# A change to a kernel

A Trainium2 kernel in raw Bass. Each change is traced through the code before it is run; then its result is given, and at the end why.

## The inputs

From the reference program:

~~~python
kernel_name = 'mk_adj_preln_d1_adj_r2_b2a7dd'
_drawn_inputs = setup_inputs
def setup_inputs(seed: int=0):
    np.random.seed(seed)
    _w = jnp.asarray
    def _rec_inputs():
        import jax
        import jax.numpy as jnp
        _gk = jax.random.key(seed)
        x = 7.22e-05 + 1 * jax.random.normal(jax.random.fold_in(_gk, 1), (4096, 512), jnp.float32)
        _a = jax.random.bernoulli(jax.random.fold_in(_gk, 2), 0.00195312, (4096, 4096))
        _a = jnp.logical_or(_a, jnp.swapaxes(_a, -1, -2))
        _a = jnp.logical_or(_a, jnp.eye(4096, dtype=bool))
        _af = _a.astype(jnp.float32)
        adj = _af
        return (x, adj)
    x, adj = _rec_inputs()
    def _L0_gnn_setup():
        import jax, jax.numpy as jnp
        import numpy as np
        N = 4096
        D = 512
        key = jax.random.key(seed)
        ks = jax.random.split(key, 13)
        w_scale = 1.0 / np.sqrt(D)
        inp = {'query': jax.random.normal(ks[0], (N, D), dtype=jnp.float32), 'key': jax.random.normal(ks[1], (N, D), dtype=jnp.float32), 'value': jax.random.normal(ks[2], (N, D), dtype=jnp.float32), 'adj_matrix': jax.random.randint(ks[3], (N, N), 0, 2).astype(jnp.float32), 'Wq': jax.random.normal(ks[4], (D, D), dtype=jnp.float32) * w_scale, 'bq': jax.random.normal(ks[5], (D,), dtype=jnp.float32) * 0.01, 'Wk': jax.random.normal(ks[6], (D, D), dtype=jnp.float32) * w_scale, 'bk': jax.random.normal(ks[7], (D,), dtype=jnp.float32) * 0.01, 'Wv': jax.random.normal(ks[8], (D, D), dtype=jnp.float32) * w_scale, 'bv': jax.random.normal(ks[9], (D,), dtype=jnp.float32) * 0.01, 'Wm': jax.random.normal(ks[10], (D, D), dtype=jnp.float32) * w_scale, 'bm': jax.random.normal(ks[11], (D,), dtype=jnp.float32) * 0.01}
        return inp
    _L0_gnn_all = _L0_gnn_setup()
    _L0_gnn_in = {k: v for k, v in _L0_gnn_all.items() if k in ('key', 'value', 'Wq', 'bq', 'Wk', 'bk', 'Wv', 'bv', 'Wm', 'bm')}
    del _L0_gnn_all
    return {'x': x, 'adj': adj, 'L0_gnn_key': _L0_gnn_in['key'], 'L0_gnn_value': _L0_gnn_in['value'], 'L0_gnn_Wq': _L0_gnn_in['Wq'], 'L0_gnn_bq': _L0_gnn_in['bq'], 'L0_gnn_Wk': _L0_gnn_in['Wk'], 'L0_gnn_bk': _L0_gnn_in['bk'], 'L0_gnn_Wv': _L0_gnn_in['Wv'], 'L0_gnn_bv': _L0_gnn_in['bv'], 'L0_gnn_Wm': _L0_gnn_in['Wm'], 'L0_gnn_bm': _L0_gnn_in['bm']}
def setup_inputs(seed=0):
    import zlib
    import numpy as np
    out = dict(_drawn_inputs(seed))
    spreads = {}
    factors = {'L0_gnn_bq': 64.0, 'L0_gnn_bk': 64.0, 'L0_gnn_bv': 6.089, 'L0_gnn_bm': 5.69}
    for name, (base, spread) in spreads.items():
        noise = np.random.default_rng([zlib.crc32(name.encode()), seed]).standard_normal(out[name].shape)
        drawn = base * np.exp(spread * noise) if base else spread * noise
        out[name] = jnp.asarray(drawn.astype(out[name].dtype))
    for name, factor in factors.items():
        out[name] = (out[name] * factor).astype(out[name].dtype)
    return out
~~~

## The kernel

This version passes the check below. Parts that the changes do not touch are left out, as marked.

~~~python
import concourse.bass as bass
from concourse import mybir
from contextlib import ExitStack
def adjacency_attention(nc, x, adj, key, value, Wq, bq, Wk, bk, Wv, bv, Wm, bm, out):
    fp32 = mybir.dt.float32
    fp16 = mybir.dt.float16
    bf16 = mybir.dt.bfloat16
    i32 = mybir.dt.int32
    ALU = mybir.AluOpType
    ACT = mybir.ActivationFunctionType
    X = mybir.AxisListType.X
    ABSMAX = bass.bass_isa.ReduceOp.absmax
    P = 128
    N, D = x.shape
    M = key.shape[0]
    ND = D // P
    CW = 512
    CM = CW // P
    NC = M // CW
    NB = N // P
    STEPS = NB * NC
    PASS = 2 * NC
# ... lines 23 to 25 left out
    NPAIR = NC // 2
    ADJ_SLOTS = 2
    EPS = 1e-5
    ROOT = float(N) ** 0.5
    TOP = 8192.0
    PSCALE = 16384.0
    EXPONENT = 0x7F800000
    assert ROOT == 64.0 and NC == 8 and N % (2 * P) == 0 and M % CW == 0 and D == 4 * P
    ctx = ExitStack()
    with ctx:
        def sb(name, shape, dt=fp32):
            return ctx.enter_context(nc.sbuf_tensor(name, shape, dt))
        def sem(name):
            return ctx.enter_context(nc.semaphore(name))
        Kbuf = sb("Kbuf", [P, NC * 2048])
# ... lines 41 to 44 left out
        B_sb = sb("B_sb", [P, 2, ND, D], fp16)
# ... lines 46 to 48 left out
        xr = sb("xr", [P, D])
# ... lines 50 to 52 left out
        row = sb("row", [P, 2, D], fp16)
        drop = sb("drop", [P, CW])
# ... lines 55 to 72 stand in the diff
        smx = sb("smx", [P, 2, 2 * NPAIR + 2])
        psums = sb("psums", [P, 2, NPAIR])
# ... lines 75 to 83 stand in the diff
        Wq_sb, Wk_sb = weight(z0, 0), weight(z0, ND * D)
        Wv_sb = weight(z1, 0)
        Wm_sb = weight(B_sb[:, :, :, :].rearrange("p a k d -> p (a k d)").bitcast(fp32), 0)
        WmT = weight(z1, ND * D)
# ... lines 88 to 90 left out
        qrow = row[:, :, :].rearrange("p h d -> p (h d)").bitcast(fp32)
        wrow, once = W[1], M0[:, 0:1]
# ... lines 93 to 104 stand in the diff
            return FILLS[n] == "Wm^T"
        def reads(n, by_act):
# ... lines 107 to 123 stand in the diff
                return (xr, osb)[j - (M // P - 2)][:, :]
            return Vbuf[:, (j + 2) * D:(j + 2 + n) * D]
        def v_pair(j, half):
            at = (2 * j + half) * D
            return Vbuf[:, :].bitcast(fp16)[:, at:at + D]
# ... lines 129 to 135 left out
        k_in = [sem(f"k_in{g}") for g in range(NC)]
        v_in = [sem(f"v_in{g}") for g in range(len(V_PARTS))]
        x_in = sem("x_in")
        x2_in = sem("x2_in")
# ... lines 140 to 143 left out
        start_mm = sem("start_mm")
# ... lines 145 to 151 stand in the diff
        a_small, b_small = sem("a_small"), sem("b_small")
# ... lines 153 to 159 stand in the diff
        ounit_ready = sem("ounit_ready")
        v_hi = sem("v_hi")
        v_ready = sem("v_ready")
        v_scaled = sem("v_scaled")
# ... lines 164 to 177 left out
        q_small = sem("q_small")
# ... lines 179 to 196 left out
        outp_done = sem("outp_done")
# ... lines 198 to 205 stand in the diff
        class Step:
            def __init__(self, i, j):
# ... lines 208 to 223 left out
                self.p_before = PASS // 2 * i + (j - LAG_P) // 2
                self.v_turn = PASS // 2 * i + (j - LAG_V) // 2
# ... lines 226 to 232 stand in the diff
        LAST = LAG_V + 5
# ... lines 234 to 253 left out
        def _(sp):
# ... lines 255 to 277 left out
            def step(s):
# ... lines 279 to 298 left out
                if s.c == 4 and s.has_out:
# ... lines 300 to 304 left out
                    sp.dma_start_transpose(ho[:, :, :, :].rearrange("p h s n -> p (h s) n"), rows).then_inc(o_in, 16)
                if s.pc == 5 and s.has_prep:
                    wait(sp, q_split, s.b + 1)
                    sp.sem_inc(split_seen, 1)
                    wait(sp, scores_done, NC * s.b)
                    sp.sem_inc(slot_seen, 1)
                    sp.dma_start_transpose(qT[:, 1 - s.p, :, :, :].rearrange("p h s n -> p (h s) n"), rows).then_inc(q_in, 16)
                if s.c == 0 and s.has_out:
                    o = s.b - 2
                    wait(sp, stored, 16 * o)
                    sp.dma_start(xr[:, :], x[bass.ds(o * P, P), :]).then_inc(x2_in, 16)
                if s.pc == 6 and s.more_x:
                    wait(sp, q_split, s.b + 1)
                    sp.dma_start(xq[:, :], x[bass.ds((s.b + 2) * P, P), :]).then_inc(x_in, 16)
# ... lines 319 to 325 left out
        def _(pool):
            pool.memset(mhalf[:, :], -0.5)
# ... lines 328 to 334 stand in the diff
                               base=0, pattern=[[-1, P]], channel_multiplier=1).then_inc(ident_ready, 1)
            def rstd_of(n):
# ... lines 337 to 339 left out
                nc.gpsimd.tensor_tensor(rstd[:, 1:2], rstd[:, 0:1], mhalf[:, :], ALU.pow).then_inc(root_ready, 1)
                wait(pool, root_ready, n)
# ... lines 342 to 366 stand in the diff
                    wait(pool, x2_in, 16 * (s.b - 1))
                    nc.gpsimd.tensor_tensor(xr[:, :], xr[:, :], obias[:, :], ALU.add).then_inc(xr_ready, 1)
            run(pool, step)
        @block.tensor
        def _(pe):
# ... lines 372 to 397 left out
            def flat_max(what, part, cols):
                pe.wait_ge(part_max, TOPS[what])
                for c in range(cols):
# ... lines 401 to 409 stand in the diff
                before = last_in_bank(fill)
                if before is not None:
                    by_act = read_by_act(before)
                    pe.wait_ge(start_act if by_act else start_dve, reads(before, by_act))
                elif bank_of(fill) is S[1]:
                    pe.wait_ge(aside_read, 1)
                else:
                    pe.wait_ge(q_ready, 1)
                return bank_of(fill)
            def filled(last):
                nonlocal fill
                last.then_inc(start_mm, 1)
                fill += 1
            def round_a(k, parts):
                for s in parts:
                    last = nc.tensor.matmul(bank_of(s)[:, :], Wq_sb[:, k, s * P:(s + 1) * P], Wk_sb[:, k, :],
# ... lines 426 to 440 stand in the diff
                for k in range(ND):
                    ps = bank_of_next()
                    for s in range(ND):
# ... lines 444 to 450 stand in the diff
            def transpose_key(g):
                pe.wait_ge(k_in[g], 16)
                for s in range(ND):
                    ps = bank_of_next()
# ... lines 455 to 490 left out
            def step(s):
                if s.has_scores:
# ... lines 493 to 499 left out
                    for f in range(ND):
                        last = split_product(S[s.j % 2][:, :], [qT[:, s.p, h, f, :] for h in range(2)],
# ... lines 502 to 526 stand in the diff
                    if jw % NC == 0:
# ... lines 528 to 533 left out
                    for m in range(CM):
                        tile = (jw % NC) * CM + m
                        last = split_product(O[(jw // NC) % 2][:, :], [pT[:, jw % 2, h, m, :] for h in range(2)],
                                             [v_pair(tile, h) for h in range(2)],
                                             jw % NC == 0 and m == 0, jw % NC == NC - 1 and m == CM - 1)
# ... lines 539 to 545 stand in the diff
                    if s.has_prep:
                        wait(pe, q_small, Q_SMALL * (s.b + 1) + 1)
# ... lines 548 to 554 left out
        def _(act):
# ... lines 556 to 566 left out
            fill = 0
            def high_of(dst, scale):
                nonlocal fill
# ... lines 570 to 580 stand in the diff
                    act.wait_ge(k_sum, nth)
                scrap = z1[:, 2048:3072].bitcast(bf16)
                nc.scalar.activation(scrap, k_stage(g).rearrange("p j d -> p (j d)"), ACT.Square,
# ... lines 584 to 600 stand in the diff
            for s in range(ND):
# ... lines 602 to 614 left out
            def square_value(g):
# ... lines 616 to 621 left out
                scrap = pT[:, :, :, :, :].rearrange("p a b m n -> p (a b m n)").bitcast(bf16)[:, 0:m * D]
                nc.scalar.activation(scrap, v_stage(j, m), ACT.Square, accum_out=vsum[:, g:g + 1]).then_inc(v_sum, 1)
            def value_high(j):
                if j == 0:
# ... lines 626 to 632 stand in the diff
                    if u % 2 == 0:
# ... lines 634 to 637 left out
                        wait(act, pT_in[u % 2], 16 * s.p_before)
# ... lines 639 to 653 stand in the diff
                    nc.scalar.activation(drop[:, :], Zbuf[:, s.p, s.c * CW:(s.c + 1) * CW], ACT.Abs).then_inc(abs_ready, 1)
# ... lines 655 to 674 left out
                if s.pc == 5 and s.has_prep:
                    wait(act, q_scaled, s.b + 2)
                    wait(act, h_in, 16 * (s.b + 1))
# ... lines 678 to 685 stand in the diff
            run(act, step)
        @block.vector
        def _(dve):
            def row_stats(n):
                wait(dve, x_in, 16 * n)
                nc.vector.bn_stats(bn[:, :], xq[:, :]).then_inc(bn_ready, 1)
            def mean_var():
                nc.vector.bn_aggr(mv[:, :], bn[:, :]).then_inc(stats_ready, 1)
# ... lines 694 to 703 stand in the diff
                    dve.wait_ge(aside_read, 1)
                else:
                    wait(dve, dot_done, n)
                nc.vector.scalar_tensor_tensor(out=q, in0=M1[:, :], scalar=ast[:, 5:6], in1=qbias[:, :],
                                               op0=ALU.mult, op1=ALU.add).then_inc(q_small, 1)
                wait(dve, q_small, first + 1)
                nc.vector.tensor_reduce(qst[:, 0:1], q, X, ALU.max, apply_absolute_value=True).then_inc(q_small, 1)
                wait(dve, q_small, first + 2)
                nc.vector.tensor_scalar_max(qst[:, 1:2], qst[:, 0:1], 2.0 ** -20).then_inc(q_small, 1)
                wait(dve, q_small, first + 3)
                nc.vector.tensor_scalar(qst[:, 2:3].bitcast(i32), qst[:, 1:2].bitcast(i32), EXPONENT, None,
                                        ALU.bitwise_and).then_inc(q_small, 1)
                wait(dve, q_small, first + 4)
# ... lines 717 to 728 stand in the diff
                wait(dve, mix_ready, n)
                nc.vector.tensor_scalar(rs[:, p, 3, a:b], rs[:, p, 0, a:b], qst[:, 5:6], 1.0 / ROOT, ALU.mult, ALU.mult)
                nc.vector.tensor_scalar(rs[:, p, 1, a:b], rs[:, p, 0, a:b], 1e-5, None, ALU.mult)
                nc.vector.tensor_scalar(rs[:, p, 2, a:b], rs[:, p, 0, a:b], -1e9, None, ALU.mult).then_inc(units_ready, 1)
# ... lines 733 to 754 left out
            nc.vector.tensor_scalar(xq[:, :], xq[:, :], rstd[:, 2:3], None, ALU.mult).then_inc(xs_ready, 1)
            def widest(what, cols):
                n = TOPS[what]
# ... lines 758 to 766 stand in the diff
                dve.wait_ge(chain, 2)
                nc.vector.reciprocal(st[:, 3:4], st[:, 2:3]).then_inc(chain, 1)
                nc.vector.tensor_scalar(st[:, 5:6], st[:, 2:3], unit_of, None, ALU.mult)
# ... lines 770 to 775 stand in the diff
            def key_scales(what):
# ... lines 777 to 783 stand in the diff
                dve.wait_ge(k_small, first + 2)
                nc.vector.reciprocal(kst[:, 2, a:b], kst[:, 1, a:b]).then_inc(k_small, 1)
                nc.vector.tensor_scalar(kst[:, 5, a:b], kst[:, 1, a:b], 1.0 / (TOP * TOP * ROOT), None, ALU.mult)
                dve.wait_ge(k_small, first + 3)
                nc.vector.tensor_scalar(kst[:, 4, a:b], kst[:, 2, a:b], TOP, None, ALU.mult)
                nc.vector.tensor_scalar(kst[:, 3, a:b], kst[:, 2, a:b], TOP * TOP * ROOT, None, ALU.mult).then_inc(k_small, 1)
            fill = 0
            def low_of(high, low, scale):
                nonlocal fill
                dve.wait_ge(start_hi, sum(f not in ("Wm^T", "bias") for f in FILLS[:fill + 1]))
# ... lines 794 to 813 stand in the diff
                low_of(A_sb[:, 0, s, :], A_sb[:, 1, s, :], ast[:, 4:5])
# ... lines 815 to 833 stand in the diff
            widest("K1", 1).then_inc(wide_done, 1)
            key_low(1)
# ... lines 836 to 847 stand in the diff
            def add_bias():
# ... lines 849 to 853 left out
            def step(s):
                r = s.p
# ... lines 856 to 872 stand in the diff
                    wait(dve, drop_ready, s.t)
# ... lines 874 to 876 left out
                if s.has_max:
# ... lines 878 to 884 left out
                    if s.c == 0:
# ... lines 886 to 893 left out
                        nc.vector.tensor_reduce(smx[:, q, 2 * NPAIR:2 * NPAIR + 1], smx[:, q, 0:NPAIR], X, ALU.max).then_inc(rowmax_ready, 1)
                        wait(dve, rowmax_ready, 3 * s.b)
                        nc.vector.tensor_scalar(smx[:, q, 2 * NPAIR + 1:2 * NPAIR + 2], smx[:, q, 2 * NPAIR:2 * NPAIR + 1], -1.0, None,
# ... lines 897 to 912 stand in the diff
                    u = s.j - LAG_P
                    wait(dve, p_hi, s.t - LAG_P + 1)
# ... lines 915 to 956 stand in the diff
                    normalise(s.b + 2)
# ... lines 958 to 973 left out
                if s.pc == 2 and s.has_prep:
                    wait(dve, h_split, s.b + 1)
                    row_dot(s.b + 2)
# ... lines 977 to 983 stand in the diff
                if s.c == 6 and s.has_out:
# ... lines 985 to 1011 left out
~~~

## The check

Each version is built for the chip and then run in the instruction-level simulator with its race detector on. The run must end, and the outputs must be finite and agree with the reference within bounds. A version can fail by a data race, a semaphore race, a deadlock, NaN or inf, wrong values, a read of memory that it has not written, or a refusal by the build. The simulator fills memory that was never written with NaN and refuses most reads of bytes that still belong to an earlier tile.

## Change 1, to the kernel above

~~~diff
--- before.py
+++ after.py
@@ -55,18 +55,19 @@
         qbias = sb("qbias", [P, D])
         obias = sb("obias", [P, D])
         ident = sb("ident", [P, P])
-        SMALL = {"bqc": ND, "bkc": ND, "bvc": ND, "ksum": NC, "vsum": NC + 2, "wmax": 4, "ast": 7, "bst": 7, "vst": 7,
-                 "bn": 6, "mv": 2, "rstd": 3, "qst": 6, "rsum": 3}
+        SMALL = {"bqc": ND, "bkc": ND, "bvc": ND, "ksum": NC, "vsum": NC + 2, "wmax": 5, "ast": 7, "vb": 8,
+                 "bn": 6, "mv": 2, "rstd": 3, "qst": 6, "qfirst": 6, "rsum": 3}
         small = sb("small", [P, sum(SMALL.values())])
         def small_of(name):
             at = sum(list(SMALL.values())[:list(SMALL).index(name)])
             return small[:, at:at + SMALL[name]]
-        bqc, bkc, bvc, ksum, vsum, wmax, ast, bst, vst, bn, mv, rstd, qst, rsum = [small_of(name) for name in SMALL]
-        ones, gmax = sb("ones", [1, P]), sb("gmax", [1, 8])
+        bqc, bkc, bvc, ksum, vsum, wmax, ast, vb, bn, mv, rstd, qst, qfirst, rsum = [small_of(name) for name in SMALL]
+        b_scale, v_scale = vb[:, 6:7], vb[:, 7:8]
+        gmax = sb("gmax", [1, 8])
         kst = sb("kst", [P, 7, NPAIR])
-        fixed = sb("fixed", [P, 7])
+        fixed = sb("fixed", [P, 8])
         mhalf, half, hscale, eps, ounit, qk = [fixed[:, k:k + 1] for k in (0, 1, 3, 4, 5, 6)]
-        halves = fixed[:, 1:3]
+        halves, one = fixed[:, 1:3], fixed[0:1, 7:8]
         rs = sb("rs", [P, 2, 4, NPAIR])
         unit = sb("unit", [P, 2, NPAIR])
         cmx = sb("cmx", [P, 2, NC])
@@ -75,9 +76,9 @@
         def bank(name):
             return ctx.enter_context(nc.psum_tensor(name, [P, 512], fp32))
         S = [bank("S0"), bank("S1")]
-        W = [bank("W0"), bank("W1")]
-        O = [bank("O0"), bank("O1")]
-        M0, M1 = bank("M0"), bank("M1")
+        R = ctx.enter_context(nc.psum_tensor("R", [P, 4, 512], fp32))
+        W, O, M0 = [R[:, 0, :], bank("W1")], [R[:, 1, :], R[:, 2, :]], R[:, 3, :]
+        M1 = bank("M1")
         z0, z1 = Zbuf[:, 0, :], Zbuf[:, 1, :]
         def weight(z, at):
             return z[:, at:at + ND * D].rearrange("p (k d) -> p k d", k=ND)
@@ -93,12 +94,17 @@
         FIRST_KEYS = 2
         FILLS = ["A"] * ND
         for g in range(NC):
-            FILLS += ["Wm^T"] * ND * (g == 6) + ["B"] * (g == 8) + [g] * ND
-        FILLS += ["B"] * ND + ["bias"]
+            FILLS += ["Wm^T"] * ND * (g == 5) + [g] * ND
+        FILLS += ["bias"] + ["B"] * ND
         RING = [W[0], O[0], O[1], M0]
         ROUND = {0: [W[0], O[0], O[1], S[0]], 1: [W[0], O[0], O[1], S[0]], 2: [W[0], O[0], O[1], S[1]]}
         def bank_of(n):
-            return ROUND.get(n // ND, RING)[n % ND]
+            if FILLS[n] == "bias":
+                return M1
+            return ROUND.get(n // ND, RING)[(n - (FILLS[n] == "B")) % ND]
+        def pair_of_banks(n):
+            h = (n - (FILLS[n] == "B")) % ND // 2
+            return R[:, 2 * h:2 * h + 2, :].rearrange("p b n -> p (b n)")
         def last_in_bank(n):
             return max((k for k in range(n) if bank_of(k) is bank_of(n)), default=None)
         def read_by_act(n):
@@ -107,17 +113,17 @@
             return sum(read_by_act(k) == by_act for k in range(n + 1))
         def last_fill(what):
             return max(n for n, f in enumerate(FILLS) if f == what)
-        V_SQUARES = [0, 0, 1, 2, 4, 6, 8, 10]
-        V_TILES = [0] * 8 + [4 * n for n in range(9)]
-        V_FIRST = V_TILES.count(0) - 1
+        V_SQUARES = [0, 0, 0, 0, 1, 3, 6, 10]
+        V_TILES = [0] * 10 + [4 * n for n in range(1, 9)]
         HS = 512.0
         def k_stage(g):
             return Kbuf[:, g * 2048:(g + 1) * 2048].rearrange("p (j d) -> p j d", j=CM)
-        def k_pair(g, half, s):
+        def k_pair(g, half, s, n=1):
             at = (g * 2 + half) * ND * CW + s * CW
-            return Kbuf[:, :].bitcast(fp16)[:, at:at + CW]
+            return Kbuf[:, :].bitcast(fp16)[:, at:at + n * CW]
         V_PARTS = [(g * CM, CM) for g in range(NC - 1)] + [(M // P - 4, 2), (M // P - 2, 1), (M // P - 1, 1)]
-        B_STEPS, BIAS_STEP = {5: (0,), 6: (1,), 7: (2, 3)}, 8
+        WM_STEP, BIAS_STEP, B_STEPS, B_OUT = 2, 5, {6: 0, 7: 1, 8: 2, 9: 3}, 10
+        VB_LARGEST, VB_SCALES = 7, 8
         V_LOADS = [(1, 2), (3, 4), (5, 6), (7, 8, 9)]
         def v_stage(j, n=1):
             if j >= M // P - 2:
@@ -145,7 +151,7 @@
         start_act = sem("start_act")
         start_dve = sem("start_dve")
         start_hi = sem("start_hi")
-        aside_mm = sem("aside_mm")
+        aside_mm, b_round = sem("aside_mm"), sem("b_round")
         aside_read = sem("aside_read")
         part_max, flat_done, wide_done, top_ready, top_all = (sem("part_max"), sem("flat_done"), sem("wide_done"),
                                                               sem("top_ready"), sem("top_all"))
@@ -153,7 +159,7 @@
         ones_ready = sem("ones_ready")
         k_sum = sem("k_sum")
         k_sum2 = sem("k_sum2")
-        dot_done, mix_ready, units_ready = sem("dot_done"), sem("mix_ready"), sem("units_ready")
+        dot_done, mix_ready, units_ready, first_units = sem("dot_done"), sem("mix_ready"), sem("units_ready"), sem("first_units")
         k_small = sem("k_small")
         v_small = sem("v_small")
         v_sum = sem("v_sum")
@@ -198,8 +204,8 @@
         xr_ready = sem("xr_ready")
         res_ready = sem("res_ready")
         Q_SMALL = 5
-        TOPS = {"A": 1, "K0": 2, "K1": 3, "K2": 4, "B": 5, "V": 6}
-        KPAIRS = {"K0": (0, 1), "K1": (1, 2), "K2": (2, 4)}
+        TOPS = {"A": 1, "K0": 2, "K1": 3, "K2": 4, "K3": 5, "VB": 6}
+        KPAIRS = {"K0": (0, 1), "K1": (1, 2), "K2": (2, 3), "K3": (3, 4)}
         def wait(eng, s, v):
             if not (isinstance(v, int) and v <= 0):
                 eng.wait_ge(s, v)
@@ -226,7 +232,7 @@
                 self.pc = self.c - 1 if fixed and t < NC else self.c
                 self.adj_n = (PASS // ADJ_SLOTS) * i + j // ADJ_SLOTS
         def by_pool(j):
-            return j % 4 == 3 and j > 3
+            return j % 4 == 3
         def in_pairs(eng, j):
             n = sum(by_pool(k) == by_pool(j) for k in range(j + 1))
             eng.wait_ge(v_ready2 if by_pool(j) else v_ready, n)
@@ -328,7 +334,7 @@
             pool.memset(halves, 0.5)
             pool.memset(hscale[:, :], HS)
             pool.memset(eps[:, :], EPS)
-            pool.memset(ones[:, :], 1.0)
+            pool.memset(one, 1.0)
             pool.memset(ident[:, :], 0.0).then_inc(ident_ready, 1)
             pool.wait_ge(ident_ready, 1)
             pool.affine_select(out=ident[:, :], in_=ident[:, :], compare_op=ALU.not_equal, fill=1.0,
@@ -342,25 +348,43 @@
                 nc.gpsimd.tensor_tensor(rstd[:, 2:3], rstd[:, 1:2], hscale[:, :], ALU.mult).then_inc(rstd_ready, 1)
             rstd_of(1)
             def root_of(what):
-                n = TOPS[what]
-                a, b = KPAIRS.get(what, (0, 1))
-                pool.wait_ge(wide_done, n)
-                nc.gpsimd.tensor_tensor(gmax[0:1, 4:4 + b - a], gmax[0:1, 0:b - a], halves[0:1, 0:b - a], ALU.pow)\
+                pool.wait_ge(wide_done, TOPS[what])
+                nc.gpsimd.tensor_tensor(gmax[0:1, 5:6], gmax[0:1, 2:3] if what == "VB" else gmax[0:1, 0:1], half[0:1, :], ALU.pow)\
                     .then_inc(top_ready, 1)
+            def first_row_units(k):
+                pool.wait_ge(k_small, 4 * (k + 1))
+                pool.wait_ge(q_small, Q_SMALL)
+                pool.wait_ge(mix_ready, 1)
+                nc.gpsimd.tensor_scalar(unit[:, 0, k:k + 1], kst[:, 5, k:k + 1], qfirst[:, 2:3], None, ALU.mult)
+                nc.gpsimd.tensor_scalar(rs[:, 0, 0, k:k + 1], kst[:, 3, k:k + 1], qfirst[:, 3:4], None, ALU.mult).then_inc(first_units, 1)
+                pool.wait_ge(first_units, 2 * k + 1)
+                nc.gpsimd.tensor_scalar(rs[:, 0, 3, k:k + 1], rs[:, 0, 0, k:k + 1], qfirst[:, 5:6], 1.0 / ROOT, ALU.mult, ALU.mult)
+                nc.gpsimd.tensor_scalar(rs[:, 0, 1, k:k + 1], rs[:, 0, 0, k:k + 1], 1e-5, None, ALU.mult)
+                nc.gpsimd.tensor_scalar(rs[:, 0, 2, k:k + 1], rs[:, 0, 0, k:k + 1], -1e9, None, ALU.mult).then_inc(first_units, 1)
             root_of("K0")
             root_of("K1")
-            root_of("K2")
+            first_row_units(0)
+            first_row_units(1)
             def step(s):
                 if s.pc == 0 and s.has_prep:
                     rstd_of(s.b + 2)
-                if isinstance(s.t, int) and s.t == V_FIRST - 1:
-                    root_of("V")
+                if isinstance(s.t, int):
+                    if s.t == 0:
+                        root_of("K2")
+                    if s.t == 1:
+                        first_row_units(2)
+                    if s.t == 2:
+                        root_of("K3")
+                    if s.t == 3:
+                        first_row_units(3)
+                    if s.t == VB_LARGEST:
+                        root_of("VB")
                 if isinstance(s.t, int) and s.t < len(V_TILES) - 1:
                     for j in range(V_TILES[s.t], V_TILES[s.t + 1]):
                         if by_pool(j):
                             pool.wait_ge(v_hi, j + 1)
-                            nc.gpsimd.tensor_scalar(v_stage(j), v_stage(j), vst[:, 4:5], None, ALU.mult).then_inc(v_scaled, 1)
-                            pool.wait_ge(v_scaled, j // 4)
+                            nc.gpsimd.tensor_scalar(v_stage(j), v_stage(j), v_scale, None, ALU.mult).then_inc(v_scaled, 1)
+                            pool.wait_ge(v_scaled, sum(by_pool(k) for k in range(j + 1)))
                             nc.gpsimd.tensor_tensor(v_pair(j, 1), v_stage(j), v_pair(j, 0), ALU.subtract)\
                                 .then_inc(v_ready2, 1)
                 if s.c == 2 and s.has_out:
@@ -401,9 +425,10 @@
                     last = nc.tensor.matmul(M1[0:1, c * P:(c + 1) * P], part[:, c:c + 1], ident[:, :], start=True, stop=True)
                 last.then_inc(flat_done, 1)
             def spread_max(what):
-                a, b = KPAIRS.get(what, (0, 1))
-                pe.wait_ge(top_ready, TOPS[what])
-                nc.tensor.matmul(M1[:, 300:300 + b - a], ones[0:1, :], gmax[0:1, 4:4 + b - a], start=True, stop=True)\
+                first = 4 if what in ("A", "VB") else 5
+                cols = 2 if what == "VB" else 1
+                pe.wait_ge(top_ready, 7 if what == "VB" else TOPS[what])
+                nc.tensor.matmul(M1[:, 400:400 + cols], one.to_broadcast([1, P]), gmax[0:1, first:first + cols], start=True, stop=True)\
                     .then_inc(top_all, 1)
             fill = 0
             def bank_of_next():
@@ -426,15 +451,21 @@
                                             start=(k == 0), stop=(k == ND - 1))
                     if k == ND - 1:
                         filled(last)
-            def product_b(s):
-                ps = bank_of_next()
-                if s == 0:
+            def product_b(k):
+                if k == 0:
                     pe.wait_ge(start_act, ND)
                     pe.wait_ge(wv_in, 16)
-                for k in range(ND):
-                    last = nc.tensor.matmul(ps[:, :], Wv_sb[:, k, s * P:(s + 1) * P], WmT[:, k, :],
+                    pe.wait_ge(start_dve, reads(FILLS.index("bias"), False))
+                for s in range(ND):
+                    last = nc.tensor.matmul(bank_of(fill + s)[:, :], Wv_sb[:, k, s * P:(s + 1) * P], WmT[:, k, :],
                                             start=(k == 0), stop=(k == ND - 1))
-                filled(last)
+                last.then_inc(b_round, 1)
+                if k == ND - 1:
+                    for s in range(ND):
+                        skip_fill()
+            def skip_fill():
+                nonlocal fill
+                fill += 1
             def transpose_wm():
                 pe.wait_ge(m_in, 16)
                 wmv = Wm_sb.rearrange("f s (e k) -> f s k e", k=ND)
@@ -444,7 +475,9 @@
                         last = nc.tensor.transpose(blk(ps, s), wmv[:, s, k, :], ident[:, :])
                     filled(last)
             def out_bias():
-                ps = bank_of_next()
+                ps = bank_of(fill)
+                pe.wait_ge(q_small, Q_SMALL + 1)
+                pe.wait_ge(start_act, ND)
                 for k in range(ND):
                     last = nc.tensor.matmul(ps[:, :], bvrep[:, k, :], WmT[:, k, :], start=(k == 0), stop=(k == ND - 1))
                 filled(last)
@@ -502,25 +535,26 @@
                                              [k_pair(s.c, h, f) for h in range(2)], f == 0, f == ND - 1)
                     last.then_inc(scores_done, 1)
                 if isinstance(s.t, int):
+                    if s.t == 0:
+                        flat_max("K2", kst[:, 6, 2:3], 1)
                     if s.t == 2:
-                        spread_max("K2")
-                    if s.t == 4:
-                        spread_max("B")
-                        transpose_wm()
+                        flat_max("K3", kst[:, 6, 3:4], 1)
+                    if s.t == VB_LARGEST + 1:
+                        spread_max("VB")
                     if s.t < NC - FIRST_KEYS:
                         transpose_key(s.t + FIRST_KEYS)
-                    if s.t == 1:
-                        flat_max("K2", kst[:, 6, 2:4], 2)
-                    if s.t == 3:
-                        flat_max("B", wmax[:, 2:4], 2)
-                    if s.t == V_FIRST:
-                        spread_max("V")
-                    for k in B_STEPS.get(s.t, ()):
-                        product_b(k)
-                    if s.t == V_FIRST - 1:
-                        flat_max("V", vst[:, 0:1], 1)
+                    if s.t == 0:
+                        spread_max("K2")
+                    if s.t == WM_STEP:
+                        transpose_wm()
+                    if s.t == 2:
+                        spread_max("K3")
                     if s.t == BIAS_STEP:
                         out_bias()
+                    if s.t in B_STEPS:
+                        product_b(B_STEPS[s.t])
+                    if s.t == VB_LARGEST:
+                        flat_max("VB", wmax[:, 2:5], 3)
                 if s.has_V:
                     jw = s.j - LAG_V
                     wait(pe, pT_in[jw % 2], 16 * (s.v_turn + 1))
@@ -539,7 +573,9 @@
                     last.then_inc(pv_done, 1)
                 if s.pc == 3 and s.has_prep:
                     if isinstance(s.t, int) and s.t < NC:
-                        pe.wait_ge(b_small, 1)
+                        pe.wait_ge(k_small, 4 * NPAIR)
+                    elif isinstance(s.t, int) and s.t < PASS:
+                        pe.wait_ge(v_small, 1)
                     project_q(s.b + 2, s.b - 2)
                 if s.c == 6 and s.has_out:
                     wait(pe, o_in, 16 * (s.b - 1))
@@ -570,11 +606,19 @@
                 act.wait_ge(start_mm, fill + 1)
                 nc.scalar.activation(dst, bank_of(fill)[:, :], ACT.Copy, scale=scale).then_inc(start_hi, 1)
                 fill += 1
+            def high_of_pair(dst, scale):
+                nonlocal fill
+                nc.scalar.activation(dst, pair_of_banks(fill), ACT.Copy, scale=scale).then_inc(start_hi, 2)
+                fill += 2
             def key_high(g):
-                act.wait_ge(k_small, 4 * (1 if g < 2 else 2 if g < 4 else 3))
+                act.wait_ge(k_small, 4 * (g // 2 + 1))
                 act.wait_ge(start_mm, last_fill(g) + 1)
-                for s in range(ND):
-                    high_of(k_pair(g, 0, s), kst[:, 4, g // 2:g // 2 + 1])
+                if g < FIRST_KEYS:
+                    for s in range(ND):
+                        high_of(k_pair(g, 0, s), kst[:, 4, g // 2:g // 2 + 1])
+                else:
+                    for s in range(0, ND, 2):
+                        high_of_pair(k_pair(g, 0, s, 2), kst[:, 4, g // 2:g // 2 + 1])
             def square_key(g, nth):
                 act.wait_ge(k_in[g], 16)
                 if nth > 0:
@@ -584,17 +628,20 @@
                                      accum_out=ksum[:, g:g + 1]).then_inc(k_sum, 1)
             def weights_transposed():
                 nonlocal fill
-                act.wait_ge(k_sum, 7)
-                act.wait_ge(k_sum2, 1)
-                for k in range(ND):
-                    act.wait_ge(start_mm, fill + 1)
-                    nc.scalar.activation(WmT[:, k, :], bank_of(fill)[:, :], ACT.Copy).then_inc(start_act, 1)
-                    fill += 1
-            def high_b(s):
-                if s == 0:
-                    act.wait_ge(b_small, 4)
-                    act.wait_ge(start_mm, FILLS.index("Wm^T") + ND)
-                high_of(B_sb[:, 0, s, :], bst[:, 4:5])
+                act.wait_ge(k_sum, NC)
+                for k in range(0, ND, 2):
+                    act.wait_ge(start_mm, fill + 2)
+                    nc.scalar.activation(WmT[:, k:k + 2, :].rearrange("p k d -> p (k d)"), pair_of_banks(fill), ACT.Copy).then_inc(start_act, 2)
+                    fill += 2
+            def skip_bias():
+                nonlocal fill
+                fill += 1
+            def high_b():
+                nonlocal fill
+                act.wait_ge(b_small, 1)
+                act.wait_ge(b_round, ND)
+                for s in range(0, ND, 2):
+                    high_of_pair(B_sb[:, 0, s:s + 2, :].rearrange("p k d -> p (k d)"), b_scale)
             square_key(0, 0)
             square_key(1, 1)
             act.wait_ge(a_small, 4)
@@ -626,7 +673,7 @@
                     act.wait_ge(v_small, 4)
                 if j >= 2:
                     in_pairs(act, j - 2)
-                nc.scalar.activation(v_pair(j, 0), v_stage(j), ACT.Copy, scale=vst[:, 4:5]).then_inc(v_hi, 1)
+                nc.scalar.activation(v_pair(j, 0), v_stage(j), ACT.Copy, scale=v_scale).then_inc(v_hi, 1)
             def step(s):
                 if s.has_P:
                     u = s.j - LAG_P
@@ -639,15 +686,16 @@
                     if isinstance(s.t, int) and s.t - LAG_P == SECOND_ROW:
                         in_pairs(act, M // P - 1)
                     if isinstance(s.t, int) and s.t == LAG_P:
-                        act.wait_ge(start_mm, len(FILLS))
+                        act.wait_ge(start_mm, FILLS.index("bias") + 1)
                     nc.scalar.activation(rows_p(s)[:, 0, :], probs_of(u), ACT.Copy, scale=PSCALE).then_inc(p_hi, 1)
                 if isinstance(s.t, int):
                     if s.t == 0:
-                        square_key(7, 6)
-                    if s.t == 4:
-                        weights_transposed()
+                        square_key(6, 6)
                     if s.t < NC - FIRST_KEYS:
                         key_high(s.t + FIRST_KEYS)
+                    if s.t == B_OUT:
+                        skip_bias()
+                        high_b()
                 if s.has_scores:
                     wait(act, z1_ready, s.t + 1)
                     wait(act, cmax_ready, s.t)
@@ -678,8 +726,10 @@
                     wait(act, o_in, 16 * (s.b - 1))
                     nc.scalar.activation(row[:, 0, :], xq[:, :], ACT.Copy).then_inc(q_hi, 1)
                 if isinstance(s.t, int):
-                    for k in B_STEPS.get(s.t, ()):
-                        high_b(k)
+                    if s.t == 0:
+                        square_key(7, 7)
+                    if s.t == WM_STEP:
+                        weights_transposed()
                     if s.t < len(V_SQUARES) - 1:
                         for g in range(V_SQUARES[s.t], V_SQUARES[s.t + 1]):
                             square_value(g)
@@ -694,10 +744,10 @@
             def normalise(n):
                 wait(dve, stats_ready, n)
                 nc.vector.tensor_scalar(xq[:, :], xq[:, :], mv[:, 0:1], 0.0, ALU.subtract, ALU.max).then_inc(xn_ready, 1)
-            def row_dot(n):
+            def row_dot(n, qst=qst):
                 nc.vector.tensor_tensor_reduce(out=xq[:, :], in0=xq[:, :], in1=wrow[:, :], scale=1.0, scalar=0.0, op0=ALU.mult,
                                                op1=ALU.add, accum_out=qst[:, 4:5]).then_inc(dot_done, 1)
-            def row_scales(n, q):
+            def row_scales(n, q, qst=qst):
                 first = Q_SMALL * (n - 1)
                 wait(dve, qp_done, n)
                 if isinstance(n, int) and n == 1:
@@ -717,12 +767,12 @@
                 nc.vector.reciprocal(qst[:, 3:4], qst[:, 2:3]).then_inc(q_small, 1)
                 wait(dve, q_small, first + 5)
                 nc.vector.tensor_scalar(q, q, qst[:, 3:4], TOP, ALU.mult, ALU.mult).then_inc(q_scaled, 1)
-            def row_mix(n, scale):
+            def row_mix(n, scale, qst=qst):
                 wait(dve, dot_done, n)
                 nc.vector.tensor_scalar(qst[:, 5:6], qst[:, 4:5], scale, qk, ALU.mult, ALU.add).then_inc(mix_ready, 1)
             def row_units(n, p, a, b, before):
                 wait(dve, q_small, Q_SMALL * n)
-                dve.wait_ge(k_small, 4 * min(b, 3))
+                dve.wait_ge(k_small, 4 * NPAIR)
                 nc.vector.tensor_scalar(unit[:, p, a:b], kst[:, 5, a:b], qst[:, 2:3], None, ALU.mult)
                 nc.vector.tensor_scalar(rs[:, p, 0, a:b], kst[:, 3, a:b], qst[:, 3:4], None, ALU.mult).then_inc(units_ready, 1)
                 wait(dve, units_ready, before + 1)
@@ -758,9 +808,9 @@
                 dve.wait_ge(flat_done, n)
                 wait(dve, top_all, n - 1)
                 return nc.vector.tensor_reduce(gmax[0:1, 0:cols], M1[0:1, 0:cols * P].rearrange("p (c n) -> p c n", c=cols), X, ALU.max)
-            def scale_of(st, chain, what, least, top, unit_of):
+            def scale_of(st, chain, what, col, least, top, unit_of):
                 dve.wait_ge(top_all, TOPS[what])
-                nc.vector.tensor_scalar_max(st[:, 0:1], M1[:, 300:301], least).then_inc(chain, 1)
+                nc.vector.tensor_scalar_max(st[:, 0:1], M1[:, col:col + 1], least).then_inc(chain, 1)
                 dve.wait_ge(chain, 1)
                 nc.vector.tensor_scalar(st[:, 2:3].bitcast(i32), st[:, 0:1].bitcast(i32), EXPONENT, None,
                                         ALU.bitwise_and).then_inc(chain, 1)
@@ -770,6 +820,19 @@
                 dve.wait_ge(chain, 3)
                 nc.vector.tensor_scalar(st[:, 4:5], st[:, 3:4], top, None, ALU.mult)
                 nc.vector.tensor_scalar(st[:, 6:7], st[:, 3:4], 1.0 / unit_of, None, ALU.mult).then_inc(chain, 1)
+            def product_scales():
+                dve.wait_ge(top_all, TOPS["VB"])
+                nc.vector.tensor_scalar_max(vb[:, 0:2], M1[:, 400:402], 2.0 ** -40).then_inc(v_small, 1)
+                dve.wait_ge(v_small, 1)
+                nc.vector.tensor_scalar(vb[:, 2:4].bitcast(i32), vb[:, 0:2].bitcast(i32), EXPONENT, None,
+                                        ALU.bitwise_and).then_inc(v_small, 1)
+                dve.wait_ge(v_small, 2)
+                nc.vector.reciprocal(vb[:, 4:6], vb[:, 2:4]).then_inc(v_small, 1)
+                dve.wait_ge(v_small, 3)
+                nc.vector.tensor_scalar(v_scale, vb[:, 5:6], 2 * TOP, None, ALU.mult).then_inc(v_small, 1)
+                nc.vector.tensor_scalar(b_scale, vb[:, 4:5], 2 * TOP / D, None, ALU.mult).then_inc(b_small, 1)
+                nc.vector.scalar_tensor_tensor(out=ounit[:, :], in0=vb[:, 2:3], scalar=D / (4 * TOP * TOP), in1=vb[:, 3:4],
+                                               op0=ALU.mult, op1=ALU.mult).then_inc(ounit_ready, 1)
             def largest_keys(what, a, b):
                 nc.vector.tensor_reduce(kst[:, 6, a:b], ksum[:, 2 * a:2 * b].rearrange("p (a b) -> p a b", b=2), X, ALU.max)\
                     .then_inc(part_max, 1)
@@ -777,7 +840,7 @@
                 a, b = KPAIRS[what]
                 first = 4 * (TOPS[what] - TOPS["K0"])
                 dve.wait_ge(top_all, TOPS[what])
-                nc.vector.tensor_scalar_max(kst[:, 0, a:b], M1[:, 300:300 + b - a], 2.0 ** -40).then_inc(k_small, 1)
+                nc.vector.tensor_scalar_max(kst[:, 0, a:b], M1[:, 400:400 + b - a], 2.0 ** -40).then_inc(k_small, 1)
                 dve.wait_ge(k_small, first + 1)
                 nc.vector.tensor_scalar(kst[:, 1, a:b].bitcast(i32), kst[:, 0, a:b].bitcast(i32), EXPONENT, None,
                                         ALU.bitwise_and).then_inc(k_small, 1)
@@ -794,20 +857,26 @@
                 nc.vector.scalar_tensor_tensor(out=low, in0=bank_of(fill)[:, :], scalar=scale, in1=high,
                                                op0=ALU.mult, op1=ALU.subtract).then_inc(start_dve, 1)
                 fill += 1
+            def low_of_pair(high, low, scale):
+                nonlocal fill
+                dve.wait_ge(start_hi, sum(f not in ("Wm^T", "bias") for f in FILLS[:fill + 2]))
+                nc.vector.scalar_tensor_tensor(out=low, in0=pair_of_banks(fill), scalar=scale, in1=high,
+                                               op0=ALU.mult, op1=ALU.subtract).then_inc(start_dve, 2)
+                fill += 2
             def largest(at, weights):
                 for n, w in enumerate(weights):
                     last = nc.vector.tensor_reduce(wmax[:, at + n:at + n + 1], w.rearrange("p k d -> p (k d)"), X,
                                                    ALU.max, apply_absolute_value=True)
                 return last
-            def widest_product(what):
-                widest(what, 2).then_inc(wide_done, 1)
+            def widest_product(what, cols):
+                widest(what, cols).then_inc(wide_done, 1)
                 dve.wait_ge(wide_done, TOPS[what])
                 nc.vector.tensor_tensor(gmax[0:1, 4:5], gmax[0:1, 0:1], gmax[0:1, 1:2], ALU.mult).then_inc(top_ready, 1)
             for k in range(ND):
                 dve.wait_ge(w_in[k], 32)
             largest(0, (Wq_sb, Wk_sb)).then_inc(part_max, 1)
-            widest_product("A")
-            scale_of(ast, a_small, "A", 2.0 ** -40, 2 * TOP / D, D / (2 * TOP) / HS)
+            widest_product("A", 2)
+            scale_of(ast, a_small, "A", 400, 2.0 ** -40, 2 * TOP / D, D / (2 * TOP) / HS)
             dve.wait_ge(k_sum, 2)
             largest_keys("K0", 0, 1)
             for s in range(ND):
@@ -815,19 +884,15 @@
             h_low(1)
             widest("K0", 1).then_inc(wide_done, 1)
             key_scales("K0")
-            def square_key(g):
-                dve.wait_ge(k_in[g], 16)
-                rows = k_stage(g).rearrange("p j d -> p (j d)")
-                scrap = z1[:, 3072:4096].bitcast(bf16)
-                nc.vector.tensor_tensor_reduce(out=scrap, in0=rows, in1=rows, scale=1.0, scalar=0.0, op0=ALU.mult,
-                                               op1=ALU.add, accum_out=ksum[:, g:g + 1]).then_inc(k_sum2, 1)
             def key_low(g):
-                for s in range(ND):
-                    low_of(k_pair(g, 0, s), k_pair(g, 1, s), kst[:, 4, g // 2:g // 2 + 1])
-            def low_b(s):
-                low_of(B_sb[:, 0, s, :], B_sb[:, 1, s, :], bst[:, 4:5])
+                if g < FIRST_KEYS:
+                    for s in range(ND):
+                        low_of(k_pair(g, 0, s), k_pair(g, 1, s), kst[:, 4, g // 2:g // 2 + 1])
+                else:
+                    for s in range(0, ND, 2):
+                        low_of_pair(k_pair(g, 0, s, 2), k_pair(g, 1, s, 2), kst[:, 4, g // 2:g // 2 + 1])
             key_low(0)
-            row_scales(1, qrow)
+            row_scales(1, qrow, qfirst)
             dve.wait_ge(k_sum, 4)
             largest_keys("K1", 1, 2)
             q_low(1, 0)
@@ -836,12 +901,12 @@
             dve.wait_ge(xs_ready, 1)
             dve.wait_ge(xT_done, 1)
             dve.wait_ge(aside_mm, 3)
-            row_dot(1)
+            row_dot(1, qfirst)
             dve.wait_ge(aside_read, 2)
-            row_mix(1, 1.0 / HS)
-            row_units(1, 0, 0, 1, 0)
+            row_mix(1, 1.0 / HS, qfirst)
             key_scales("K1")
-            row_units(1, 0, 1, 2, 2)
+            dve.wait_ge(k_sum, 6)
+            largest_keys("K2", 2, 3)
             def skip_wm():
                 nonlocal fill
                 fill += ND
@@ -856,17 +921,14 @@
                 z = Zbuf[:, r, s.c * CW:(s.c + 1) * CW]
                 if s.has_scores:
                     if isinstance(s.t, int) and s.t < NC:
-                        dve.wait_ge(units_ready, 2 * min(s.c // 2 + 1, 3))
+                        dve.wait_ge(first_units, 2 * (s.c // 2 + 1))
                     elif s.c == 0:
-                        wait(dve, units_ready, 2 * s.b + 6)
-                    if isinstance(s.t, int) and s.t == NC:
-                        dve.wait_ge(start_mm, last_fill("B") + 1)
+                        wait(dve, units_ready, 2 * s.b)
+                    if isinstance(s.t, int) and NC <= s.t < NC + ND:
+                        dve.wait_ge(part_max, TOPS["VB"])
+                        dve.wait_ge(b_round, s.t - NC + 1)
                     if isinstance(s.t, int) and s.t == NC + NC // 2:
-                        dve.wait_ge(start_mm, len(FILLS))
-                    if isinstance(s.t, int) and s.t == 2:
-                        widest("K2", 2).then_inc(wide_done, 1)
-                    if isinstance(s.t, int) and s.t == 4:
-                        widest_product("B")
+                        dve.wait_ge(start_mm, FILLS.index("bias") + 1)
                     wait(dve, scores_done, s.t + 1)
                     wait(dve, adj_in[s.j % ADJ_SLOTS], 16 * (s.adj_n + 1))
                     wait(dve, p_lo, s.t - PASS + 1)
@@ -897,16 +959,18 @@
                                                 ALU.mult).then_inc(smax_ready, 1)
                 if isinstance(s.t, int):
                     if s.t == 0:
-                        square_key(6)
+                        widest("K2", 1).then_inc(wide_done, 1)
                     if s.t == 1:
-                        dve.wait_ge(k_sum, 7)
-                        dve.wait_ge(k_sum2, 1)
-                        largest_keys("K2", 2, 4)
+                        key_scales("K2")
+                        dve.wait_ge(k_sum, 8)
+                        largest_keys("K3", 3, 4)
                     if s.t == 2:
-                        key_scales("K2")
-                        row_units(1, 0, 2, 4, 4)
-                    if s.t == 4:
-                        scale_of(bst, b_small, "B", 2.0 ** -40, 2 * TOP / D, D / (2 * TOP))
+                        widest("K3", 1).then_inc(wide_done, 1)
+                    if s.t == 3:
+                        key_scales("K3")
+                    if s.t == VB_LARGEST:
+                        dve.wait_ge(v_sum, len(V_PARTS))
+                        nc.vector.tensor_reduce(wmax[:, 4:5], vsum[:, :], X, ALU.max).then_inc(part_max, 1)
                 if s.pc == 0 and s.has_prep:
                     row_stats(s.b + 2)
                 if s.has_P:
@@ -915,42 +979,39 @@
                     nc.vector.scalar_tensor_tensor(out=rows_p(s)[:, 1, :], in0=probs_of(u), scalar=PSCALE,
                                                    in1=rows_p(s)[:, 0, :], op0=ALU.mult, op1=ALU.subtract).then_inc(p_lo, 1)
                 if isinstance(s.t, int) and s.t < NC - FIRST_KEYS:
-                    if s.t == 4:
+                    key_low(s.t + FIRST_KEYS)
+                    if s.t == WM_STEP:
                         skip_wm()
-                    key_low(s.t + FIRST_KEYS)
+                if isinstance(s.t, int):
+                    if s.t == VB_SCALES:
+                        product_scales()
                 if s.has_scores:
                     wait(dve, abs_ready, s.t + 1)
                     if s.pc == 0 and s.has_prep:
                         wait(dve, bn_ready, s.b + 2)
                     nc.vector.tensor_scalar(drop[:, :], drop[:, :], rs[:, r, 1, s.c // 2:s.c // 2 + 1], rs[:, r, 2, s.c // 2:s.c // 2 + 1], ALU.is_lt, ALU.mult)\
                         .then_inc(drop_ready, 1)
-                if isinstance(s.t, int) and s.t == V_FIRST:
-                    scale_of(vst, v_small, "V", 2.0 ** -40, 2 * TOP, 1.0 / (2 * TOP))
-                    dve.wait_ge(v_small, 4)
-                    nc.vector.tensor_tensor(ounit[:, :], vst[:, 5:6], bst[:, 5:6], ALU.mult).then_inc(ounit_ready, 1)
+                if isinstance(s.t, int) and s.t == B_OUT:
+                    for k in range(0, ND, 2):
+                        low_of_pair(*[B_sb[:, h, k:k + 2, :].rearrange("p k d -> p (k d)") for h in range(2)], b_scale)
                 if isinstance(s.t, int) and s.t < len(V_TILES) - 1:
                     for j in range(V_TILES[s.t], V_TILES[s.t + 1]):
                         if not by_pool(j):
                             dve.wait_ge(v_hi, j + 1)
-                            nc.vector.scalar_tensor_tensor(out=v_pair(j, 1), in0=v_stage(j), scalar=vst[:, 4:5],
+                            nc.vector.scalar_tensor_tensor(out=v_pair(j, 1), in0=v_stage(j), scalar=v_scale,
                                                            in1=v_pair(j, 0), op0=ALU.mult, op1=ALU.subtract)\
                                 .then_inc(v_ready, 1)
                 if isinstance(s.t, int):
-                    if s.t == V_FIRST - 1:
-                        dve.wait_ge(v_sum, len(V_PARTS))
-                        nc.vector.tensor_reduce(vst[:, 0:1], vsum[:, :], X, ALU.max).then_inc(part_max, 1)
-                    for k in B_STEPS.get(s.t, ()):
-                        low_b(k)
-                    if s.t == V_FIRST - 1:
-                        widest("V", 1).then_inc(wide_done, 1)
                     if s.t == BIAS_STEP:
                         add_bias()
-                    if s.t == 1:
+                    if s.t == VB_LARGEST - 2:
                         dve.wait_ge(m_in, 16)
                         largest(2, (Wm_sb,))
-                    if s.t == 2:
+                    if s.t == VB_LARGEST - 1:
                         dve.wait_ge(wv_in, 16)
-                        largest(3, (Wv_sb,)).then_inc(part_max, 1)
+                        largest(3, (Wv_sb,))
+                    if s.t == VB_LARGEST:
+                        widest_product("VB", 3)
                 if s.pc == 0 and s.has_prep:
                     mean_var()
                 if s.pc == 1 and s.has_prep:
@@ -977,7 +1038,7 @@
                 if s.pc == 3 and s.has_prep:
                     row_scales(s.b + 2, xq[:, :])
                     row_mix(s.b + 2, rstd[:, 1:2])
-                    row_units(s.b + 2, 1 - s.p, 0, NPAIR, 2 * s.b + 6)
+                    row_units(s.b + 2, 1 - s.p, 0, NPAIR, 2 * s.b)
                 if s.pc == 5 and s.has_prep:
                     wait(dve, q_hi, s.b + 2)
                     nc.vector.tensor_tensor(row[:, 1, :], xq[:, :], row[:, 0, :], ALU.subtract).then_inc(q_split, 1)
~~~

### Trace

1. Hunks in order.
- SBUF columns: `wmax` 5, `bst`/`vst` merged into `vb` of 8, `qfirst` added, `ones` replaced by `one` in `fixed`.
- PSUM: W0, O0, O1 and M0 become slices of `R` [P,4,512].
- `FILLS`: `Wm^T` before key 5, then "bias" (bank M1), then "B". `pair_of_banks` is new.
- `V_SQUARES`, `V_TILES` and the step constants change.
- New semaphores: `b_round`, `first_units`.
- `TOPS`/`KPAIRS`: K0 to K3, then VB. `by_pool` now includes j=3.
- Pool computes the first row's units.
- PE runs B over four steps; the flat and spread orders change, with the spread at M1 column 400.
- ACT evacuates in pairs, squares keys 6 and 7, and skips the bias fill.
- DVE evacuates in pairs, and `product_scales` replaces two scale chains.

2. Space. `SMALL` was 75 columns and is now 76. `ones` (512 bytes) goes and `fixed` gains one column, so SBUF shrinks. PSUM: S0, S1, R (4 banks), W1 and M1 make 8 banks, an exact fit. Bank identity: `RING` and `ROUND` hold the same list objects, so `bank_of(k) is bank_of(n)` still works.

3. Fill numbering. A is 0–3, keys 0–4 are 4–23, Wm^T 24–27, keys 5–7 28–39, bias 40, B 41–44. For B, `(n - 1) % 4` gives 0..3, which is W0, O0, O1, M0; `pair_of_banks(41)` is R[0:2] and for 43 it is R[2:4]. They agree. For keys 2 and up n%4 gives the same ring. PE order: t=2 transposes key 4 and then Wm; t=3, 4, 5 transpose keys 5, 6, 7; t=5 runs the bias; B starts at t=6. ACT at t=2 runs `key_high(4)`, later `weights_transposed`; DVE at t=2 runs `key_low(4)` and then `skip_wm`. ACT skips the bias at t=10 before `high_b`. All three match, provided `add_bias` advances the DVE fill; its body is left out.

4. Pair semaphores. `high_of_pair` adds 2 to `start_hi` after reading both banks; `low_of_pair` waits for the count over `FILLS[:fill + 2]` (B's first pair: 4+32+2=38). `start_dve` and `start_act` also jump by 2, only after both banks are read, so odd waits in `bank_of_next` are conservative. Before the pair reads, `key_high` waits `last_fill(g) + 1`, and `weights_transposed` waits `fill + 2`. Each PE rewrite thus follows the reads. The ACT and DVE operands are fp16 or fp32 in SBUF with a contiguous 1024-element view of R, and the SBUF writes match that length.

5. Is M1 overwritten before a read? K2 flat at t=0 waits `part_max` 4, incremented after `key_scales("K1")`. K3 flat at t=2 waits 5, issued after `key_scales("K2")`. The row-2 projection at t=4 waits `k_small` 16, past the K3 read. The bias at t=5 waits `q_small` 6, row 2's read of M1. VB's flat at t=7 needs `part_max` 6, a DVE increment issued after `add_bias`; PE also waited for `start_dve` at t=6. The row-3 projection at t=11 waits `v_small` 1, the read of columns 400:402. Three flat columns end at 384, below 400. No overlap remains.

6. `gmax` and the top counters. `wide_done` runs A1, K0 2, K1 3, K2 4, K3 5, VB 6. `top_ready` gets one for each, and two for VB (DVE product in column 4, Pool root in column 5), hence the wait for 7. `first` is 4 for A and VB, 5 for keys, matching the writers. `widest` waits `top_all` n-1, so no column is overwritten while PE reads it. VB columns are Wm, Wv, V; the product uses 0 and 1, the root uses 2.

7. Scales. `vb[:,4:6]` are reciprocals; `v_scale` takes column 5 and `b_scale` column 4. `ounit` = vb2·vb3·D/(4·TOP²), equal to the removed D/(2·TOP) times 1/(2·TOP). The waits on `v_small` 1, 2, 3 separate the DVE read-after-writes, as the Trainium skill's Vector page demands on one engine. ACT's `value_high` waits 4 and `high_b` waits `b_small` 1.

8. First-row units. Pool waits `k_small` 4(k+1), `q_small` 5 and `mix_ready` 1, reads `qfirst`, and waits `first_units` 2k+1 before reusing rs[0]. The GPSIMD page's cross-core hazard does not arise, since these are per-partition operands and a wait is present anyway. DVE waits 2, 4, 6, 8 at c=0, 2, 4, 6. Row 2 writes `qst`, not `qfirst`. `units_ready` now starts at 0: row 2 brings it to 2, and b=1 waits 2.

9. Cycle test. DVE t=0: widest K2 needs PE's t=0 flat, after the t=0 scores. Pool root K2 follows; PE spreads; DVE t=1 runs `key_scales("K2")`. `k_sum` 8 at DVE t=1 needs ACT's squares of 6 and 7 at t=0, both free of DVE t=1. At t=2 PE flattens K3 before transposing, so DVE can go on to `key_low(4)`, which frees banks for Wm; the spread follows. DVE t=3 runs `key_scales("K3")`; ACT's `key_high(6)` at t=4 needs 16. VB: squares end at ACT t=6, DVE reduces at t=7, PE flattens at the end of t=7, and the t=8 spread feeds DVE t=8. No cycle appears.

10. B inputs. Rounds run at t=6..9. DVE overwrites Wv slice k at t=8+k after `b_round` k+1; WmT (columns 2048 on) from t=12, after `b_round` 4 and `start_mm` 41. B no longer raises `start_mm`, and both printed end waits were lowered to 41. Each B group keeps its own bank, so the PSUM page's `first_mm` clearing across groups is harmless. `high_b` overwrites Wm's bytes after the transposes and, through `b_small`, after DVE's `largest(2, …)`. The removed `k_sum2` waits go with their only printed increment.

11. `pe.wait_ge(start_dve, reads(FILLS.index("bias"), False))` asks for 4+32+1=37. Does DVE reach 37? Only if `add_bias` increments `start_dve`. The body is left out; the read-count scheme counts every non-`Wm^T` fill there, so nothing printed contradicts it.

12. Values. V work moves to t=9..16: `V_TILES` has 18 entries, the last trip 28..31. Pool counts for j=3, 7, … are 1, 2, …, and `in_pairs` counts per class, so `v_pair(j)` still follows `stage(j-2)`. Open point: ACT's `in_pairs(act, M // P - 1)` falls at LAG_P + SECOND_ROW, which must exceed 16, and t=16 must be an integer step. Those constants are left out. The first PV into O[0] must also follow the t=10 B reads; its waits are partly left out.

13. The operand `one.to_broadcast([1, P])` is one partition with a step-0 free dimension. Pool writes it before `ident_ready`, which precedes any use of `ident`.

14. No printed line shows a fault. What remains open is the start count at product_b (37), LAG_P + SECOND_ROW beyond t=16, and PV against the B evacuation; if one of the first two broke, a hang would come first. The riskiest new access is DVE overwriting Wv and WmT while B accumulates, closed by `dve.wait_ge(b_round, s.t - NC + 1)`. The forecast is a pass.

Verdict before the run: it passes the check (chance of passing: 70 in 100).

### Result

The version failed with a data race.

~~~text
RaceCondition: Single-core race (core 0)
READ(xr) without proper synchronization with prior op WRITE(xr) that updates x2_in to 16, but this READ only waited on x2_in >= 0. The prior op is SDMA packets on HWDGE queue of SP (qSPDynamicHW) engines 0,1,2,3,4,5,6,7,8,9,10,11,12,13,14,15 (#63 on engine 0).
Prior Instruction I-178 :  SP DMACopy out=[dt.float32@xr_set:[[512, 128], [1, 512]]] in=[dt.float32@in_x_dram_set:[[512, 128], [1, 512]]] queue=qSPDynamicHW mode=Copy oob_is_err=True cce_op=AluOpType.bypass single_packet=False ant_dge_precooked=True  update:S[x2_in]+=16
Current Instruction I-3635 : ACT Activation wait:S[v_ready]>=22 out=[dt.float16@Vbuf_set+30720:[[32768, 128], [1, 512]]] in=[dt.float32@xr_set:[[512, 128], [1, 512]], 0, dt.float32@small_set+49:[[76, 128], [1, 1]], 0] func=ActivationFunctionType.Copy  update:S[v_hi]++1
~~~

## Trying a fix

The message sets SP's load of `xr` (I-178, raising `x2_in` to 16) against ACT's read of `xr` (I-3635, waiting `v_ready` 22). `v_stage(30)` is `xr`, and `in_pairs(act, 28)` gives 29 - 7 = 22, so the read is `value_high(30)`. The new `V_TILES` is the line that set it off: tiles 28..31 move from t=15 to t=16. There SP, at c=0 with o=0, reloads `xr` behind `wait(sp, stored, 0)`, which is no wait. Step 12 recorded the shift and missed this load. SP must wait until both ACT and DVE have read tile 30. `v_ready` 24 supplies that, since DVE's product for tile 30 follows `v_hi` 31. Waiting at the load keeps the new V schedule. Tile 31 uses `osb`, whose writers are likely later.

~~~diff
--- before.py
+++ after.py
@@ -319,4 +319,6 @@
                     o = s.b - 2
                     wait(sp, stored, 16 * o)
+                    if isinstance(s.t, int) and s.t == PASS:
+                        in_pairs(sp, M // P - 2)
                     sp.dma_start(xr[:, :], x[bass.ds(o * P, P), :]).then_inc(x2_in, 16)
                 if s.pc == 6 and s.more_x:
~~~

The load now starts after DVE's 24th `v_ready` increment, and so after both reads of `xr`. ACT and DVE at t=16 need nothing printed that SP issues later, and Pool takes the loaded row only at c=2, so no cycle shows. The remaining risks are a left-out SP dependence, the `osb` stage of tile 31, or a second fault behind this one, such as the first PV against the evacuation of B. A pass is more likely than not. Chance of passing: 73 in 100.

The patched version passed the check.

The run confirms that `in_pairs(sp, M // P - 2)` removes the reported race and that no second fault follows in the simulator; the patched version was not run on a chip. It cures the fault: 24 is the count at which DVE has read tile 30, no later. It gives up the overlap of the first `xr` load, and of SP's later issues, with the last V tiles. Ending `V_TILES` one trip earlier is another possible place to mend; it was not run, and it would again rest on SP waits that are not printed. That the writers of `osb` come later remains a guess at left-out lines.

## Why change 1 failed

The deciding rule is the message's: a read and a DMA write of the same bytes need synchronization. The Trainium skill's architecture page calls engines independent unless semaphores order them, so a chip could split x instead of V there (not run). Before the change, tile 30 was consumed one step before SP's load; the SP waits that made this distance enough are likely among the lines left out.

The trace in hindsight. Step 12 went wrong. It correctly moved "V work" to "t=9..16" with "the last trip 28..31", then tested only the Pool and `in_pairs` counts, the step of ACT's last `in_pairs` wait and the first PV against the B reads. It did not ask whether the staging memory of the last tiles stays unwritten one step longer.

The printed `return (xr, osb)[j - (M // P - 2)][:, :]` names that memory, and Pool's `16 * (s.b - 1)` confirms that the first load of an x row into it belongs to b=2, the step block that starts at t=16. Listing the writers of `xr` would have shown the collision.

Step 14 therefore ranked the wrong access as riskiest, and said that no printed line shows a fault. It also expected a hang first if one of the first two of its open points broke, and the staging memory was not among its open points. The patched version adds one wait at that load and passes, so none of the open points stopped the run.

To carry over. When a change delays the consumption of staged tiles, find every buffer the staging function returns, including borrowed ones, and check that its next writer is ordered after its last reader, by a wait of its own or through a chain of other waits. A wait for 0 orders nothing on the pass where it asks for 0.
